# A change to a kernel

A Trainium2 kernel in raw Bass for eight cores. Each change is traced through the code before it is run; then its result is given, and at the end why.

## The inputs

From the reference program:

~~~python
kernel_name = 'mk_decoder_postln_d2_seqx_r8_44b737'
~~~

The reference program's inputs, by name, type and shape, before any split over the cores:

~~~text
x: float32 [32, 64, 256]
ctx_1024: float32 [32, 64, 128]
mask_BxS2_bf1: bool [32, 64]
L0_attn_Wq: float32 [256, 256]
L0_attn_Wk: float32 [16, 256]
L0_attn_Wv: float32 [16, 256]
L0_attn_Wo: float32 [256, 256]
L0_xattn_Wq: float32 [256, 2048]
L0_xattn_Wk: float32 [128, 2048]
L0_xattn_Wv: float32 [128, 2048]
L0_xattn_Wo: float32 [2048, 256]
L0_xattn_gq: float32 [128]
L0_xattn_gk: float32 [128]
L0_ffn_w_gate: int8 [256, 1024]
L0_ffn_w_up: int8 [256, 1024]
L0_ffn_w_down: int8 [1024, 256]
L0_ffn_s_gate: float32 [1024]
L0_ffn_s_up: float32 [1024]
L0_ffn_s_down: float32 [256]
L1_attn_Wq_c: float32 [256, 64]
L1_attn_Wq_up: float32 [64, 2048]
L1_attn_Wk: float32 [256, 128]
L1_attn_Wv: float32 [256, 128]
L1_attn_W_comp: float32 [4096, 128]
L1_attn_q_norm_w: float32 [128]
L1_attn_k_norm_w: float32 [128]
L1_attn_sink: float32 [16]
L1_attn_Wg: float32 [4, 512, 256]
L1_attn_Wo: float32 [1024, 256]
L1_xattn_Wq: float32 [256, 2048]
L1_xattn_Wk: float32 [128, 1024]
L1_xattn_Wv: float32 [128, 1024]
L1_xattn_Wo: float32 [2048, 256]
L1_ffn_wq_gate: int32 [704, 256]
L1_ffn_s_gate: float32 [704]
L1_ffn_wq_up: int32 [704, 256]
L1_ffn_s_up: float32 [704]
L1_ffn_wq_down: int32 [256, 704]
L1_ffn_s_down: float32 [256]
~~~

## The kernel

This version passes the check below. Parts that the changes do not touch are left out, as marked.

~~~python
from contextlib import ExitStack
import concourse.bass as bass
from concourse import mybir
F32 = mybir.dt.float32
BF16 = mybir.dt.bfloat16
F32R = mybir.dt.float32r
I32 = mybir.dt.int32
I8 = mybir.dt.int8
U8 = mybir.dt.uint8
ALU = mybir.AluOpType
ACT = mybir.ActivationFunctionType
AX = mybir.AxisListType
NCORES = 8
P = 128
B, T, D = 32, 64, 256
CB = B // NCORES
CN = CB * T
NT = CN // P
KD = D // P
H, HD = 16, 128
NP = H // 2
NU = H // 4
KV = 8
NB = 4
W1 = T + NB
NEG = -1e30
LN_EPS = 1e-5
FF0 = 1024 // P
# ... lines 29 to 35 stand in the diff
    early = [("k0", i) for i in range(8)] + turned0(0) + turned0(1)
    for p in range(NP):
        early += valued0(p) + turned0(p + 2)
# ... lines 39 to 50 stand in the diff
STEPS, STEP_AT = step_order()
class Order:
    def __init__(self, eng, sem):
        self.eng, self.sem, self.n = eng, sem, 0
    def count(self, ins):
        ins.then_inc(self.sem, 1)
        self.n += 1
        return self.n
    def then(self, ins):
        self.eng.wait_ge(self.sem, self.count(ins))
def build(nc, a, out):
    ctx = ExitStack()
    step_no = {name: n for name, (n, _, _) in STEP_AT.items()}
    with ctx:
        def sb(name, shape, dt=F32):
            return ctx.enter_context(nc.sbuf_tensor(name, shape, dt))
        def sem(name):
            return ctx.enter_context(nc.semaphore(name))
# ... lines 69 to 72 left out
        def view(region, at, *shape):
            n = 1
            for s in shape:
                n *= s
            v = region[:, at:at + n]
            if len(shape) == 2:
                v = v.rearrange("p (a b) -> p a b", b=shape[1])
            if len(shape) == 3:
                v = v.rearrange("p (a b c) -> p a b c", b=shape[1], c=shape[2])
            return v
        S1 = sb("S1", [P, 8192])
        S2, S2r = two_types("S2", 4096)
        S3 = sb("S3", [P, 8192])
        S4 = sb("S4", [P, 4096])
        S5 = sb("S5", [P, 4096])
        S6, S6r = two_types("S6", 6144)
        S7, S7r = two_types("S7", 6144)
# ... lines 90 to 96 stand in the diff
        PT = sb("PT", [P, 1024])
        OT = sb("OT", [P, 2048])
        HL, HLr = two_types("HL", 2048)
        small = sb("small", [P, 640])
        identb = sb("identb", [P, P], BF16)
# ... lines 102 to 110 left out
        sinkexp8 = sb("sinkexp8", [P, NU, 8])
# ... lines 112 to 117 left out
        mv = sb("mv", [P, NT, 2])
        std, rstd = sb("std", [P, NT]), sb("rstd", [P, NT])
        cks = sb("cks", [16, 4])
        eps5, eps6, eps6b, minus128 = (sb(n, [P, 1]) for n in ("eps5", "eps6", "eps6b", "minus128"))
        ps = ctx.enter_context(nc.psum_tensor("ps", [P, 8, 512], F32))
# ... lines 123 to 137 stand in the diff
        VO = S3[:].rearrange("p (q b n) -> p q b n", b=CB, n=D)
        kT0, comp_w, kT1 = view(S4, 0, H, CN), view(S4, 0, 16 * KD, HD), view(S4, 0, KV, CN)
        kraw, qT = view(S5, 0, NT, H, HD), view(S5, 0, H, CN)
        a0q_w, rot0, a0o_w = view(S6, 0, 2 * KD, D), view(S6, 1024, 2, D), view(S6, 1536, KD, D)
        k0T, q0T, v0bd = view(S6, 2048, CN), view(S6, 2304, 2, CN), view(S6, 2816, CB, 32)
        kbd, e0 = view(S6, 2944, CB, 8 * T), view(S6, 4992, 2, 8 * T)
        wg_w, wo_w = view(S6, 0, H, D), view(S6, 4096, 8, D)
        f1d = [view(S6r, 0, 6, D), view(S6r, 6 * D, 6, D)]
        W0 = S7r
        f0g_w, f0u_w, f0d_w = view(W0, 0, KD, 1024), view(W0, 2048, KD, 1024), view(W0, 4096, FF0, D)
        f1g = [view(S7r, 2 * KD * FF1P * s, KD, FF1P) for s in range(2)]
        f1u = [view(S7r, 2 * KD * FF1P * s + KD * FF1P, KD, FF1P) for s in range(2)]
# ... lines 150 to 155 stand in the diff
        raw0 = view(HL, 0, 1536).bitcast(I32)
        SQ = view(OT, 0, 2, 4, CN)
        silu_b = view(OT, 0, 2, CN)
# ... lines 159 to 173 left out
        (d_x, d_first, d_early, d_a0, d_a0o, d_xv, d_xq, d_const, d_f0, d_l1, d_l1o, d_up, d_comp, d_x1, d_kw, d_x1q, d_f1, d_ck, d_out) = (
            sem("d_" + n) for n in ("x", "first", "early", "a0", "a0o", "xv", "xq", "const", "f0", "l1", "l1o", "up", "comp", "x1", "kw",
                                    "x1q", "f1", "ck", "out"))
        d_xk, d_xo = [sem(f"d_xk{i}") for i in range(2)], [sem(f"d_xo{i}") for i in range(2)]
        v_own, a_own, g_own = sem("v_own"), sem("a_own"), sem("g_own")
        const_v, const_g, const_a = sem("const_v"), sem("const_g"), sem("const_a")
        step_mm, step_free = sem("step_mm"), {b: sem(f"step_free{b}") for b in (0, 1, 7)}
        xt_psum, xt_ready = sem("xt_psum"), sem("xt_ready")
        y_done, y_read, ln_var, ln_log, ln_std, ln_done = (sem(n) for n in ("y_done", "y_read", "ln_var", "ln_log", "ln_std", "ln_done"))
        a0_w, a0_qmm, a0_kmm, a0_vmm, a0_q, a0_k, a0_vbd, a0_kbd = (
# ... lines 184 to 190 stand in the diff
        f_xhi, f_xlo, f_mm, f_silu, f_hid, f_hhi, f_hlo, f_down = (
            [sem(f"f{i}_{n}") for i in range(2)] for n in ("xhi", "xlo", "mm", "silu", "hid", "hhi", "hlo", "down"))
        (l_qcmm, l_qc, l_kmm, l_kcp, l_vmm, l_ckmm, l_cksum, l_ksq, l_ksum, l_kln, l_krs, l_keys, l_v, l_ckss, l_ckln, l_ckrs, l_ckv, l_ckT) = (
            sem("l_" + n) for n in ("qcmm", "qc", "kmm", "kcp", "vmm", "ckmm", "cksum", "ksq", "ksum", "kln", "krs", "keys", "v", "ckss", "ckln",
# ... lines 195 to 197 left out
        def unit(n, *more):
            U = Unit()
            U.s_done, U.s_free, U.exp, U.p_ready, U.t_done, U.pt_ready, U.o_done = (
                sem(f"{n}_{w}") for w in ("s_done", "s_free", "exp", "p_ready", "t_done", "pt_ready", "o_done"))
            return U, [sem(f"{n}_{w}") for w in more]
        U0, (U0.v_done, U0.ot_v) = unit("sa0", "v_done", "ot_v")
        U1, (U1.z_ready,) = unit("xa0", "z_ready")
# ... lines 205 to 211 stand in the diff
            return ps[:, i, 0:n]
        def step_bank(*step):
            return STEP_AT[step][1]
        def wait_copied(eng, *step):
            _, b, use = STEP_AT[step]
            eng.wait_ge(step_free[b], use)
# ... lines 218 to 220 left out
        def _(sp):
            def load(dst, src, s):
                sp.dma_start(dst, src).then_inc(s, 16)
# ... lines 224 to 232 left out
            load(X[:].rearrange("p t d -> p (t d)"), a["x"], d_x)
            load(late[:], a["late"], d_const)
            load(vmask8[:].rearrange("p t k -> p (t k)"), a["mask"], d_const)
            load(S2[:], a["x0_q"], d_xq)
            load(raw0, a["f0"], d_f0)
# ... lines 238 to 244 stand in the diff
            load(S2[:], a["x1_q"], d_x1q)
            sp.wait_ge(U1.s_done, NU)
            load(S4[:], a["l1_comp"], d_comp)
            sp.wait_ge(y_done, 3)
            load(kwB, a["kw_row"].partition_broadcast(16), d_kw)
            sp.wait_ge(l_ckv, 1)
            for b in range(CB):
                sp.dma_start(vals[T:W1, b, :], ckv[NB * b:NB * b + NB, :]).then_inc(d_ck, 16)
            sp.wait_ge(step_mm, step_no["v1", NP - 1, 1] + 1)
# ... lines 254 to 262 left out
        def _(g):
# ... lines 264 to 270 left out
            for b in range(CB):
                g.tensor_tensor(kbd[:, b, :].rearrange("p (h k) -> p h k", k=T),
                                k0T[:, b * T:(b + 1) * T].unsqueeze(1).broadcast_to([P, 8, T]),
                                headmask.unsqueeze(2).broadcast_to([P, 8, T]), ALU.mult).then_inc(a0_kbd, 1)
            for i in range(8):
# ... lines 276 to 278 left out
                g.tensor_tensor(ksq[:, i, :], raw, raw, ALU.mult).then_inc(k_sq, 1)
            g.wait_ge(d_f0, 16)
            for c in range(N_F0):
                cut = slice(768 * c, 768 * c + 768)
                g.tensor_copy(W0[:, cut], raw0.bitcast(I8)[:, cut]).then_inc(f0_cvt, 1)
            g.wait_ge(k_rs, 1)
            for i in range(8):
                t, q = i % 2, i // 2
# ... lines 287 to 297 stand in the diff
                g.tensor_tensor(x1q_lo[:, :, cut], x1q_w[:, :, cut], x1q_hi[:, :, cut].bitcast(F32), ALU.subtract).then_inc(q1_wlo, 1)
            for n, (w, src, p, at) in enumerate(f1_parts):
                g.wait_ge(f1_hi, n + 1)
                lo, hi = w[1][(p,) + at], w[0][(p,) + at].bitcast(F32)
# ... lines 302 to 309 left out
            for w in f1g + f1u:
                g.tensor_scalar(w[:, :, FF1N:FF1P], ones[:].rearrange("p (k n) -> p k n", k=KD), 0.0, None, ALU.mult).then_inc(f1_cvt, 1)
        @block.tensor
        def _(pe):
            mm = pe.matmul
            issued = []
            def step(*name):
                n = len(issued)
                assert STEPS[n] == name, (STEPS[n], name)
                issued.append(name)
                _, b, use = STEP_AT[name]
                if use >= 2:
                    pe.wait_ge(step_free[b], use - 1)
                return b
# ... lines 324 to 329 left out
            def cross_keys0(i):
# ... lines 331 to 336 left out
                mm(bank(b), ctxT[:, t * P:(t + 1) * P], xk_w[:, q * 512:(q + 1) * 512], start=True, stop=True).then_inc(step_mm, 1)
# ... lines 338 to 349 left out
            def values_out(vo, p, half, o_w, slot, shared):
                b = step(vo, p, half)
                wait_copied(pe, "vt" + vo[1], slot)
                for j in range(2):
                    for l in range(2):
                        s = 2 * half + j
                        x = VT[:, slot % 2, (p % 2 if shared else l) * CN + s * T:(p % 2 if shared else l) * CN + (s + 1) * T]
                        last = mm(ps[64 * l:64 * l + 64, b, j * D:(j + 1) * D], x, o_w[:, 2 * p + l, :], start=True, stop=True,
                                  skip_group_check=True)
                last.then_inc(step_mm, 1)
# ... lines 360 to 374 left out
            def values1_pair(p):
                for half in range(2):
                    values_out("v1", p, half, x1o_w, p // 2, True)
            def keys1(i):
# ... lines 379 to 381 left out
                last.then_inc(step_mm, 1)
            def queries(name, i, w):
                b = step(name, i)
                for l in range(2):
                    h = 2 * i + l
                    for k in range(KD):
                        last = mm(ps[:, b, l * CN:(l + 1) * CN], w[:, k, h * HD:(h + 1) * HD], XT[:, k, :], start=k == 0, stop=k == 1,
                                  skip_group_check=True)
                last.then_inc(step_mm, 1)
# ... lines 391 to 396 stand in the diff
                last.then_inc(q_sum, 1)
            def query_scales(n):
                pe.wait_ge(r_row, n + 1)
# ... lines 400 to 402 left out
            def score(U, u, b, w, keys, masked=False):
                if masked:
                    mm(bank(b), identb[:], vmaskb[:].rearrange("p q t l k -> p (q t l k)"), start=True, stop=False, skip_group_check=True)
                for q in range(2):
                    for t in range(NT):
                        for l in range(2):
                            h = 4 * u + 2 * q + l
                            for j in range(2):
                                s = 2 * t + j
                                if w == T:
                                    o = ps[64 * j:64 * j + 64, b, ((q * NT + t) * 2 + l) * T:((q * NT + t) * 2 + l + 1) * T]
                                else:
                                    o = ps[64 * j:64 * j + 64, b + q, (t * 2 + l) * W1:(t * 2 + l + 1) * W1]
                                last = mm(o, qT[:, h, s * T:(s + 1) * T], keys(h, s), start=not masked, stop=True, skip_group_check=True)
                last.then_inc(U.s_done, 1)
# ... lines 418 to 425 left out
            def weigh_pairs(U, L, u):
                pe.wait_ge(U.pt_ready, u + 1)
                if u == 0:
                    pe.wait_ge(y_read, L + 1)
                for q in range(2):
                    for t in range(NT):
                        for j in range(2):
                            last = mm(ps[64 * j:64 * j + 64, 6, t * D:(t + 1) * D], PTx[:, u % 2, q, t, j * T:(j + 1) * T],
                                      VO[:, 2 * u + q, 2 * t + j, :], start=u == 0 and q == 0 and t == 0, stop=u == NU - 1 and q == 1,
                                      skip_group_check=True)
# ... lines 436 to 463 left out
            for i in range(2):
                for k in range(KD):
                    last = mm(ps[:, 5, i * CN:(i + 1) * CN], a0q_w[:, k, i * P:(i + 1) * P], XT[:, k, :], start=k == 0, stop=k == 1,
                              skip_group_check=True)
# ... lines 468 to 477 left out
            for u in range(4):
# ... lines 479 to 494 left out
                if u == 0:
                    pe.wait_ge(d_a0o, 16)
                last = mm(Yp[:, t, :], OT0[:, u % 2, :], a0o_w[:, hf, :], start=u == 0, stop=hf == 1, skip_group_check=True)
                last.then_inc(y_done if u == 3 else U0.o_done, 1)
            for i in range(8):
                cross_keysT0(i)
            wait_copied(pe, *max((n for n in STEPS if step_bank(*n) == 7), key=STEPS.index))
            transposes(1)
            pe.wait_ge(xt_ready, 1)
            pe.wait_ge(d_xq, 16)
            def score1(u):
                for i in (2 * u, 2 * u + 1):
                    wait_copied(pe, "q0", i)
# ... lines 508 to 537 left out
            def ffn(i, weights):
# ... lines 539 to 544 left out
                for j in range(nj + 2):
# ... lines 546 to 556 left out
                    if j >= 2:
                        q, m = j - 2, sizes[j - 2]
                        pe.wait_ge(f_hhi[i], q + 1)
                        if q == 0:
                            pe.wait_ge(y_read, L + 1)
                        for n, (h, w) in enumerate(downs):
                            if h is h_lo:
                                pe.wait_ge(f_hlo[i], q + 1)
                            for t in range(NT):
                                last = mm(Yp[:, t, :], h[0:m, q % 2, t * P:(t + 1) * P], w[2][0:m, q, :],
                                          start=n == 0 and q == 0 and t == 0, stop=n == len(downs) - 1 and q == nj - 1,
                                          skip_group_check=True)
# ... lines 569 to 572 left out
            for p in (2, 3):
                values1_pair(p)
            transposes(3)
            turned1(3)
            values1_pair(4)
# ... lines 578 to 596 stand in the diff
                    m4, k = divmod(n, KD)
                    for g in range(4):
                        m = 4 * m4 + g
                        last = mm(ps[32 * g:32 * g + 16, 5, 0:HD], XT[:, k, m:CN:16], comp_w[:, KD * m + k, :], start=n == 0,
                                  stop=n == 4 * KD - 1, skip_group_check=True)
                last.then_inc(l_ckmm, 1)
            def values3():
                for b in range(CB):
                    for k in range(KD):
                        last = mm(ps[0:64, 4, b * P:(b + 1) * P], XT[:, k, b * T:(b + 1) * T], v1_w[:, k, :], start=k == 0, stop=k == 1,
                                  skip_group_check=True)
# ... lines 608 to 636 stand in the diff
                pe.wait_ge(U3.ot_a, u + 1)
# ... lines 638 to 643 stand in the diff
                    for h in range(4):
                        last = mm(ps[:, 7, half * CN:(half + 1) * CN], wg_w[:, 4 * u + h, half * P:(half + 1) * P], OTu[:, u % 2, :, h, :],
                                  start=h == 0, stop=h == 3, skip_group_check=True)
                last.then_inc(g_mm, 1)
            def project(u):
                pe.wait_ge(g_cp, u + 1)
                if u == 0:
                    pe.wait_ge(y_read, 4)
                for half in range(KD):
                    for t in range(NT):
# ... lines 654 to 662 stand in the diff
                    for t in range(NT):
                        for l in range(2):
                            last = pe.transpose(ps[0:W1, 4 + q, (t * 2 + l) * P:(t * 2 + l + 1) * P], E[:, u % 2, (q * NT + t) * 2 + l, :], ident)
                last.then_inc(U3.t_done, 1)
                if u >= 1:
                    group_product(u - 1)
# ... lines 669 to 676 stand in the diff
                        last = mm(o, vals[0:W1, 2 * t + j, :], PTl[0:W1, :, t, :, j * T:(j + 1) * T], start=True, stop=True,
                                  skip_group_check=True)
                last.then_inc(U3.v_done, 1)
                if u + 2 < NU:
# ... lines 681 to 688 left out
            def score4(u):
                for i in (2 * u, 2 * u + 1):
                    wait_copied(pe, "q1", i)
# ... lines 692 to 694 left out
            for i in range(NP):
# ... lines 696 to 708 left out
                last.then_inc(step_mm, 1)
# ... lines 710 to 730 left out
        def _(act):
            act_ = act.activation
            def step_copy(dst, step):
                n, b, _ = STEP_AT[step]
                act.wait_ge(step_mm, n + 1)
                act_(dst, bank(b), ACT.Copy).then_inc(step_free[b], 1)
# ... lines 737 to 744 left out
            def values_copy(vo, p, half):
                step_copy(VO[:, p, 2 * half:2 * half + 2, :].rearrange("p b n -> p (b n)"), (vo, p, half))
# ... lines 747 to 752 left out
            def exp0(u):
                act.wait_ge(U0.s_free, u + 1)
                act_(e0[:, u % 2, :], e0[:, u % 2, :], ACT.Exp, scale=0.25).then_inc(U0.exp, 1)
# ... lines 756 to 761 left out
            act_(q0T.rearrange("p a n -> p (a n)"), bank(5), ACT.Copy).then_inc(a0_q, 1)
# ... lines 763 to 768 left out
            for u in range(4):
# ... lines 770 to 772 left out
                act_(PT0, bank(3), ACT.Copy).then_inc(U0.pt_ready, 1)
# ... lines 774 to 779 left out
                if u == 2:
                    act.wait_ge(k_red, 8)
                    act_(kss[:], kss[:], ACT.Ln, scale=1.0 / HD, bias=eps5[:, 0:1]).then_inc(k_ln, 1)
                    act.wait_ge(k_ln, 1)
                    act_(krs0[:], kss[:], ACT.Exp, scale=-0.5).then_inc(k_rs, 1)
            def turned_keys(i):
                n, b, _ = STEP_AT["kt0", i]
                act.wait_ge(step_mm, n + 1)
                act_(kT0[:, 2 * i:2 * i + 2, :].rearrange("p h n -> p (h n)"), bank(b), ACT.Copy, scale=gqk_c).then_inc(step_free[b], 1)
            act.wait_ge(const_v, 2)
            for i in range(2):
                turned_keys(i)
            ln_rstd(0)
            for i in range(2, 8, 2):
# ... lines 794 to 801 stand in the diff
            def exp_pairs(U, u):
                act.wait_ge(U.z_ready if U is U1 else U.s_free, u + 1)
                act_(E64[:, u % 2], E64[:, u % 2], ACT.Exp, scale=HD ** -0.5).then_inc(U.exp, 1)
            def turned_pairs(U, u):
# ... lines 806 to 808 left out
                act_(PTx[:, u % 2].rearrange("p q t m -> p (q t m)"), bank(2 + u % 2), ACT.Copy).then_inc(U.pt_ready, 1)
# ... lines 810 to 830 left out
            def ffn(i, sg, xt_no, L):
# ... lines 832 to 836 left out
                act_(x_hi.rearrange("p k n -> p (k n)"), bank(7), ACT.Copy).then_inc(f_xhi[i], 1)
                for j in range(nj + 1):
                    if j < nj:
# ... lines 840 to 843 left out
                        act_(silu_b[0:m, j % 2, :], ps[0:m, 2 + j % 2, 0:CN], ACT.Silu, scale=sg[0:m, j:j + 1]).then_inc(f_silu[i], 1)
                    if j >= 1:
# ... lines 846 to 849 left out
                        act_(h_hi[0:m, (j - 1) % 2, :], silu_b[0:m, (j - 1) % 2, :], ACT.Copy).then_inc(f_hhi[i], 1)
# ... lines 851 to 854 left out
            for step_ in (("v1", 2, 0), ("v1", 2, 1), ("v1", 3, 1)):
                values_copy(*step_)
            xt_copy(3)
# ... lines 858 to 889 stand in the diff
                sw = E[:, u % 2, :, 0:T]
                act_(sw, sw, ACT.Tanh, scale=1.0 / 50.0).then_inc(U3.tanh, 1)
                act.wait_ge(U3.tanh, u + 1)
                for q in range(2):
                    for l in range(2):
                        h = 4 * u + 2 * q + l
                        x = E[:, u % 2, 4 * q:4 * q + 4, 0:T].rearrange("p (t l) k -> p l t k", l=2)[:, l]
                        act_(x, x, ACT.Exp, scale=50.0, bias=sinkneg[:, h:h + 1]).then_inc(U3.exp, 1)
                act.wait_ge(U3.cz, u + 1)
# ... lines 899 to 905 stand in the diff
                    act.wait_ge(U3.v_done, u)
                act_(PT[0:W1, :].rearrange("p (q m) -> p q m", q=2), ps[0:W1, 4:6, :], ACT.Copy).then_inc(U3.pt_ready, 1)
                act.wait_ge(U3.v_done, u + 1)
                if u >= 2:
                    act.wait_ge(U3.o_done, u - 1)
                act_(OTu[:, u % 2, 1].rearrange("p h m -> p (h m)"), bank(1), ACT.Copy).then_inc(U3.ot_a, 1)
                if u + 2 < NU:
# ... lines 913 to 919 stand in the diff
                act.wait_ge(d_f1, 32)
                part = f1_f32[:, 1024 * u:1024 * u + 1024]
                act_(part, part.bitcast(I32), ACT.Identity, bias=minus128[:, 0:1]).then_inc(f1_int, 1)
            act_(f1_tail[0:64], f1_tail[0:64].bitcast(I32), ACT.Identity, bias=minus128[0:64, 0:1]).then_inc(f1_int, 1)
# ... lines 924 to 929 left out
            act_(x_hi.rearrange("p k n -> p (k n)"), bank(7), ACT.Copy).then_inc(q1_xhi, 1)
# ... lines 931 to 936 left out
            def ffn1_high(u):
                if u == 0:
                    act.wait_ge(f1_int, 5)
                for w, src, p, at in f1_parts[u:u + 1]:
                    act_(w[0][(p,) + at], src, ACT.Copy).then_inc(f1_hi, 1)
# ... lines 942 to 951 left out
        def _(v):
            order = Order(v, v_own)
            tt, ts_, red = v.tensor_tensor, v.tensor_scalar, v.tensor_reduce
            def layer_norm(L, scale_row=None):
                v.wait_ge(y_done, L + 1)
                if scale_row is None:
                    tt(Y[:], Yp, X[:], ALU.add).then_inc(y_read, 1)
# ... lines 959 to 975 left out
            def step_wait(step):
                v.wait_ge(step_mm, step_no[step] + 1)
                return step_bank(*step)
            def values_copy(vo, p, half):
                b = step_wait((vo, p, half))
                v.tensor_copy(VO[:, p, 2 * half:2 * half + 2, :].rearrange("p b n -> p (b n)"), bank(b)).then_inc(step_free[b], 1)
# ... lines 982 to 992 left out
            for j in range(2):
                cp = v.tensor_copy(v0bd[64 * j:64 * j + 64, :, 16 * j:16 * j + 16],
# ... lines 995 to 1021 left out
            def sinks():
                order.then(ts_(sinkneg[:], sinkB, 0.0, -1.0, ALU.max, ALU.mult))
                order.then(tt(sinkexp[:], sinkB, sinkneg[:], ALU.add))
                for t in range(NT):
                    pick_t = lambda x: x[:].rearrange("p u (q t l) -> p (u q) t l", q=2, t=NT)[:, :, t, :]
                    order.then(v.tensor_copy(pick_t(sink8), sinkB.rearrange("p (q l) -> p q l", l=2)))
                    cp = v.tensor_copy(pick_t(sinkexp8), sinkexp[:].rearrange("p (q l) -> p q l", l=2))
# ... lines 1029 to 1096 left out
            def query_scales(n):
                units = (slice(0, NU // 2), slice(NU // 2, NU), slice(0, NU))[n]
                v.wait_ge(r_T, n + 1)
                for t in range(NT):
                    cp = v.tensor_copy(rq[:].rearrange("p u (q t l) -> p u q t l", q=2, t=NT)[:, units, :, t, :],
# ... lines 1102 to 1132 left out
            def ffn(i, su, xt_no):
# ... lines 1134 to 1138 left out
                for j in range(nj + 1):
                    if j < nj:
                        m = sizes[j]
                        v.wait_ge(f_silu[i], j + 1)
                        v.scalar_tensor_tensor(out=silu_b[0:m, j % 2, :], in0=ps[0:m, 4 + j % 2, 0:CN], scalar=su[0:m, j:j + 1],
                                               in1=silu_b[0:m, j % 2, :], op0=ALU.mult, op1=ALU.mult).then_inc(f_hid[i], 1)
                    if j >= 1:
                        m = sizes[j - 1]
                        v.wait_ge(f_hhi[i], j)
                        tt(h_lo[0:m, (j - 1) % 2, :], silu_b[0:m, (j - 1) % 2, :], h_hi[0:m, (j - 1) % 2, :].bitcast(F32),
                           ALU.subtract).then_inc(f_hlo[i], 1)
            ffn(0, su0, 2)
# ... lines 1151 to 1160 stand in the diff
            tt(r3(l1t2[0:32, :]), r3(ps[32:64, 3, 0:CN]), sinb[32:64], ALU.mult)
# ... lines 1162 to 1176 stand in the diff
                add = tt(ckt, ckt, ps[32 * g:32 * g + 16, 5, 0:HD], ALU.add)
# ... lines 1178 to 1199 stand in the diff
                v.wait_ge(U3.v_done, u + 1)
                if u >= 2:
                    v.wait_ge(U3.o_done, u - 1)
                v.tensor_copy(OTu[:, u % 2, 0].rearrange("p h m -> p (h m)"), bank(0)).then_inc(U3.ot_v, 1)
            def front3(u):
                e = E[:, u % 2]
                v.wait_ge(U3.s_done, u + 1)
                if u >= 2:
                    v.wait_ge(U3.t_done, u - 1)
                tt(e.rearrange("p (q g) k -> p q g k", q=2), ps[:, score_bank3(u):score_bank3(u) + 2, 0:4 * W1].rearrange("p q (g k) -> p q g k", k=W1),
                   rq[:, u, :].rearrange("p (q g) -> p q g", q=2).unsqueeze(3).broadcast_to([P, 2, 4, W1]), ALU.mult).then_inc(U3.s_free, 1)
            def compressed3(u):
                e = E[:, u % 2]
                v.wait_ge(U3.s_free, u + 1)
# ... lines 1214 to 1217 left out
                tt(c, c, over(mx[:], NB + 1), ALU.subtract).then_inc(U3.cz, 1)
            def back3(u):
                e, sw, c = E[:, u % 2], E[:, u % 2, :, 0:T], cb[:, u % 2]
                v.wait_ge(U3.exp, 4 * u + 4)
                order.then(tt(sw, sw, keep.unsqueeze(1).broadcast_to([P, 8, T]), ALU.mult))
                summed = order.count(red(sm[:], sw, AX.X, ALU.add))
                v.wait_ge(U3.cexp, u + 1)
# ... lines 1225 to 1234 left out
                tt(sw, sw, over(rs[:], T), ALU.mult).then_inc(U3.p_ready, 1)
            def group_copy(u):
                v.wait_ge(g_mm, u + 1)
                if u >= 2:
                    v.wait_ge(U3.o_done, u - 1)
                v.tensor_copy(VT[:, u % 2, :], bank(7)).then_inc(g_cp, 1)
# ... lines 1241 to 1246 stand in the diff
            for u in range(NU):
                if u >= 1:
                    group_copy(u - 1)
                if u + 1 < NU:
# ... lines 1251 to 1258 left out
            tt(x_lo.rearrange("p k n -> p (k n)"), bank(7), x_hi.rearrange("p k n -> p (k n)").bitcast(F32), ALU.subtract).then_inc(q1_xlo, 1)
# ... lines 1260 to 1269 left out
def tables():
# ... lines 1271 to 1274 left out
    key = np.arange(T)
# ... lines 1276 to 1294 left out
def layouts(i):
    import numpy as np
    g = {k: np.asarray(v) for k, v in i.items()}
    straight = np.array([0, 2, 4, 6, 1, 3, 5, 7, 8, 10, 12, 14, 9, 11, 13, 15])
    partner = np.array([1, 3, 5, 7, 0, 2, 4, 6, 9, 11, 13, 15, 8, 10, 12, 14])
    heads = 16 * np.arange(H)[:, None]
    qT, kT = g["L0_attn_Wq"].T, g["L0_attn_Wk"].T
    f = np.float32
    c = tables()
    def folded(w):
        return w.reshape(-1, P, w.shape[1]).transpose(1, 0, 2).reshape(P, -1)
    def columns(x):
        y = np.zeros(-(-x.size // P) * P, f)
        y[:x.size] = x.reshape(-1)
# ... lines 1309 to 1319 stand in the diff
        "a0_o": folded(g["L0_attn_Wo"].T),
        "x0_q": folded(g["L0_xattn_Wq"]), "x0_k": g["L0_xattn_Wk"], "x0_v": g["L0_xattn_Wv"], "x0_o": folded(g["L0_xattn_Wo"]),
# ... lines 1322 to 1332 stand in the diff
        "x1_q": folded(g["L1_xattn_Wq"]), "x1": side(g["L1_xattn_Wv"], folded(g["L1_xattn_Wo"]), g["L1_xattn_Wk"]),
        "f1": side(folded(g["L1_ffn_wq_gate"].T), folded(g["L1_ffn_wq_up"].T), folded(g["L1_ffn_wq_down"].T[:640])),
        "f1_tail": g["L1_ffn_wq_down"].T[640:],
# ... lines 1336 to 1355 left out
~~~

## The check

Each version is built for the chip and then run in the instruction-level simulator with its race detector on. The run must end, and the outputs must be finite and agree with the reference within bounds. A version can fail by a data race, a semaphore race, a deadlock, NaN or inf, wrong values, a read of memory that it has not written, or a refusal by the build. The simulator fills memory that was never written with NaN and refuses most reads of bytes that still belong to an earlier tile.

## Change 1, to the kernel above

~~~diff
--- before.py
+++ after.py
@@ -29,7 +29,7 @@
 FF1_SIZES = [128] * 5 + [64]
 FF1N = 704
 FF1P = 6 * P
-BESIDE = {2: ("v1", 5, 0), 3: ("v1", 5, 1), 4: ("v1", 6, 0), 5: ("v1", 6, 1)}
+BESIDE = {1: ("v1", 5, 0), 2: ("v1", 5, 1)}
 def step_order():
     both = (0, 1)
     turned0, valued0 = (lambda p: [("vt0", p)] if p < NP else []), (lambda p: [("v0", p, j) for j in both])
@@ -39,12 +39,15 @@
     turned1, valued1 = (lambda g: [("vt1", g)]), (lambda g: [("v1", p, j) for p in (2 * g, 2 * g + 1) for j in both])
     late = [("kt0", i) for i in range(8)] + [("q0", i) for i in range(NP)]
     late += turned1(0) + turned1(1) + valued1(0) + turned1(2) + valued1(1) + turned1(3) + valued1(2)[0:2]
-    for i in range(NP):
-        late += [("ql", i)] + ([BESIDE[i]] if i in BESIDE else [])
-    late += valued1(3)[2:4] + [("k1", i) for i in range(4)] + [("q1", i) for i in range(NP)]
-    steps, uses, at = early + late, {}, {}
+    rope = []
+    for u in range(NU):
+        rope += [("qr", u), ("qp", u), ("qn", u)] + ([BESIDE[u]] if u in BESIDE else [])
+    rope += valued1(3)
+    rest = [("k1", i) for i in range(4)] + [("q1", i) for i in range(NP)]
+    steps, uses, at = early + late + rope + rest, {}, {}
+    threes = {name: (0, 1, 7)[n % 3] for n, name in enumerate(rope)}
     for n, name in enumerate(steps):
-        b = (0, 1, 7)[n % 3] if n < len(early) else n % 2
+        b = threes[name] if name in threes else (0, 1, 7)[n % 3] if n < len(early) else n % 2
         uses[b] = uses.get(b, 0) + 1
         at[name] = (n, b, uses[b])
     return steps, at
@@ -90,7 +93,7 @@
         X = sb("X", [P, NT, D])
         first = sb("first", [P, 800])
         early = sb("early", [P, 456])
-        late = sb("late", [P, 764])
+        late = sb("late", [P, 828])
         Y = sb("Y", [P, NT, D])
         VT = sb("VT", [P, 2, 2 * CN])
         Eflat = sb("E", [P, 2 * 8 * W1])
@@ -123,15 +126,15 @@
         XT, a0k_w, a0v_w = view(first, 0, KD, CN), view(first, 512, KD, P), view(first, 768, KD, 16)
         ident, causal, headmask, ctxT = view(early, 0, P), view(early, P, T), view(early, 192, 8), view(early, 200, CN)
         keep, blockmask, cols = view(late, 0, T), view(late, 64, NB), view(late, 68, 40)
-        cos1, sin1 = view(late, 108, T)[0:64], view(late, 172, T)[0:64]
-        sd0, sd1, sinkB = view(late, 236, D), view(late, 492, D), view(late, 748, H)
+        cos1, sin1, turn1 = view(late, 108, T), view(late, 172, T)[0:64], view(late, 236, T)
+        sd0, sd1, sinkB = view(late, 300, D), view(late, 556, D), view(late, 812, H)
         HI, LO = view(HLr, 0, 1024), view(HLr, 1024, 1024)
         gq_c, gk_c, gqk_c = cols[:, 0:1], cols[:, 1:2], cols[:, 2:3]
         qw_c, kw_c, qkw_c = cols[:, 3:4], cols[:, 4:5], cols[:, 5:6]
         sg0, su0 = cols[:, 6:14], cols[:, 14:22]
         sg1, su1 = cols[:, 22:28], cols[:, 28:34]
         xk_w, xv_w, xo_w = view(S1, 0, H * HD), view(S1, 2048, H, HD), view(S1, 4096, H, D)
-        x1v_w, x1o_w, x1k_w, up_w = view(S1, 0, KV, HD), view(S1, 1024, H, D), view(S1, 5120, KV, HD), view(S1, 6144, H, HD)
+        x1v_w, x1o_w, x1k_w, up_w = view(S1, 0, KV, HD), view(S1, 1024, H, D), view(S1, 5120, KV, HD), view(S1, 6144, NU, 4, P)
         f1_f32, f1_tail = view(S1, 0, 4096), view(S1, 4096, D)
         xq_w = x1q_w = view(S2, 0, KD, H * HD)
         x1q_lo = view(S2r, 0, KD, H * HD)
@@ -150,6 +153,7 @@
         qcT, keysT, vals = view(S7, 0, CN), view(S7, 256, CB, W1), view(S7, 528, CB, HD)
         l1t1, l1t2, l1k = (view(S7, 1040 + CN * j, CN) for j in range(3))
         rotA, rotB = view(S7, 1808, 2, 2 * CN), view(S7, 2832, 2, 2 * CN)
+        keysS = view(S7, 5136, CB, W1)
         x1q_hi = view(S7r, 1040, KD, H * HD)
         ckv, ckt, kwB = view(S7, 3856, HD)[0:16], view(S7, 3984, HD)[0:16], view(S7, 4112, HD)[0:16]
         cq_w, k1_w, v1_w = view(small, 0, KD, 64), view(small, 128, KD, HD), view(small, 384, KD, HD)
@@ -184,7 +188,7 @@
             sem("a0_" + n) for n in ("w", "qmm", "kmm", "vmm", "q", "k", "vbd", "kbd"))
         k_sq, k_red, k_ln, k_rs, k_norm = (sem("k_" + n) for n in ("sq", "red", "ln", "rs", "norm"))
         q_sq, q_sum, r_ln, r_row, r_T, r_rq = (sem(n) for n in ("q_sq", "q_sum", "r_ln", "r_row", "r_T", "r_rq"))
-        rot_half, rot_done = sem("rot_half"), sem("rot_done")
+        rope_done = sem("rope_done")
         f0_cvt, f1_cvt, f1_hi, f1_int = (sem(n) for n in ("f0_cvt", "f1_cvt", "f1_hi", "f1_int"))
         q1_whi, q1_wlo, q1_xhi, q1_xlo = (sem("q1_" + n) for n in ("whi", "wlo", "xhi", "xlo"))
         g_mm, g_cp = sem("g_mm"), sem("g_cp")
@@ -205,7 +209,7 @@
         U3, (U3.tanh, U3.cz, U3.cexp, U3.v_done, U3.ot_a, U3.ot_v) = unit("sa1", "tanh", "cz", "cexp", "v_done", "ot_a", "ot_v")
         U4, _ = unit("xa1")
         def scale_bank(n):
-            return (3, 7, 7)[n]
+            return (3, 7, 6)[n]
         def score_bank3(u):
             return 4 if u == 1 else 2
         def bank(i, n=512):
@@ -238,7 +242,7 @@
             load(small[:], a["l1"], d_l1)
             sp.wait_ge(step_mm, step_no["v0", NP - 1, 1] + 1)
             load(view(S1, 0, 6144), a["x1"], d_x1)
-            load(up_w[0:64], a["l1_up"].rearrange("p (h n) -> p h n", n=HD), d_up)
+            load(view(S1, 6144, 2048), a["l1_up"], d_up)
             sp.wait_ge(y_done, 1)
             load(view(S6, 0, 6144), a["l1_o"], d_l1o)
             sp.wait_ge(step_mm, step_no["q0", NP - 1] + 1)
@@ -287,11 +291,6 @@
                 raw = kraw[:, t, 4 * q:4 * q + 4, :]
                 g.tensor_tensor(raw, raw, krs0[:, t, 4 * q:4 * q + 4].unsqueeze(2).broadcast_to([P, 4, HD]),
                                 ALU.mult).then_inc(k_norm, 1)
-            for i in range(NP):
-                g.wait_ge(rot_half, i + 1)
-                g.wait_ge(q_sq, NP + i + 1)
-                g.tensor_tensor(qT[0:64, 2 * i:2 * i + 2, :].rearrange("p h n -> p (h n)"), rotA[0:64, i % 2, :], rotB[0:64, i % 2, :],
-                                ALU.add).then_inc(rot_done, 1)
             for c in range(NU):
                 cut = slice(512 * c, 512 * c + 512)
                 g.wait_ge(q1_whi, c + 1)
@@ -391,6 +390,8 @@
             def square_sums(n, u):
                 first, last_, b = ((0, 1, scale_bank(0)), (2, 3, scale_bank(1)))[u // 2] if n == 0 else (0, NU - 1, scale_bank(2))
                 pe.wait_ge(q_sq, NP * n + 2 * u + 2)
+                if n == 1 and u == 0:
+                    pe.wait_ge(y_read, 4)
                 for g in range(4):
                     last = mm(ps[32 * g:32 * g + 32, b, 0:CN], pick[:, 32 - u:64 - u], SQ[:, u % 2, g, :], start=u == first, stop=u == last_,
                               skip_group_check=True)
@@ -578,19 +579,21 @@
             pe.wait_ge(xt_ready, 2)
             pe.wait_ge(d_l1, 16)
             for k in range(KD):
-                last = mm(ps[0:64, 2, 0:CN], cq_w[:, k, :], XT[:, k, :], start=k == 0, stop=k == 1)
+                for j in range(2):
+                    last = mm(ps[64 * j:64 * j + 64, 2, 0:CN], cq_w[:, k, :], XT[:, k, :], start=k == 0, stop=k == 1, skip_group_check=True)
             last.then_inc(l_qcmm, 1)
             for k in range(KD):
                 last = mm(ps[:, 3, 0:CN], k1_w[:, k, :], XT[:, k, :], start=k == 0, stop=k == 1)
             last.then_inc(l_kmm, 1)
             def score3(u):
-                pe.wait_ge(rot_done, 2 * u + 2)
+                pe.wait_ge(rope_done, 2 * u + 2)
+                wait_copied(pe, "qn", u)
                 if u == 0:
-                    pe.wait_ge(l_keys, 2)
+                    pe.wait_ge(l_keys, 4)
                     pe.wait_ge(l_v, 1)
                 if u >= 2:
                     pe.wait_ge(U3.s_free, u)
-                score(U3, u, score_bank3(u), W1, lambda h, s: keysT[:, s, :])
+                score(U3, u, score_bank3(u), W1, lambda h, s: (keysT, keysS)[h // 2 % 2][:, s, :])
             def compressed():
                 pe.wait_ge(d_comp, 16)
                 for n in range(4 * KD):
@@ -608,29 +611,37 @@
                 last.then_inc(l_vmm, 1)
                 pe.wait_ge(l_ksq, 1)
                 mm(ps[:, 2, 0:CN], ones[:], l1k, start=True, stop=True).then_inc(l_ksum, 1)
+            def rope_pair(u):
+                qr, qp = step("qr", u), step("qp", u)
+                for a in range(2):
+                    first = mm(ps[:, qr, a * CN:(a + 1) * CN], up_w[0:64, u, a, :], qcT[0:64, :], start=True, stop=True, skip_group_check=True)
+                    second = mm(ps[:, qp, a * CN:(a + 1) * CN], up_w[64:P, u, a, :], qcT[64:P, :], start=True, stop=True, skip_group_check=True)
+                first.then_inc(step_mm, 1)
+                second.then_inc(step_mm, 1)
+            def plain(u):
+                qn = step("qn", u)
+                for a in range(2):
+                    last = mm(ps[:, qn, a * CN:(a + 1) * CN], up_w[0:64, u, 2 + a, :], qcT[0:64, :], start=True, stop=True, skip_group_check=True)
+                last.then_inc(step_mm, 1)
+            compressed()
             pe.wait_ge(l_qc, 1)
             pe.wait_ge(d_up, 16)
-            for i in range(NP):
-                b = step("ql", i)
-                for l in range(2):
-                    last = mm(ps[:, b, l * CN:(l + 1) * CN], up_w[0:64, 2 * i + l, :], qcT[0:64, :], start=True, stop=True,
-                              skip_group_check=True)
-                last.then_inc(step_mm, 1)
-                if i == 0:
-                    compressed()
-                if i == 1:
+            for u in range(NU):
+                rope_pair(u)
+                plain(u)
+                if u in BESIDE:
+                    _, p, half = BESIDE[u]
+                    values_out("v1", p, half, x1o_w, p // 2, True)
+                if u == 0:
                     values3()
-                if i == 4:
+                if u == 1:
                     pe.wait_ge(l_ckv, 1)
                     pe.wait_ge(l_kcp, 1)
                     pe.transpose(ps[:, 3, 0:16], ckv, ident[0:16, 0:16]).then_inc(l_ckT, 1)
-                if i in BESIDE:
-                    _, p, half = BESIDE[i]
-                    values_out("v1", p, half, x1o_w, p // 2, True)
-                if i >= 2 and i % 2 == 0:
-                    square_sums(1, i // 2 - 1)
-                if i in (6, 7):
-                    score3(i - 6)
+                if u >= 1:
+                    square_sums(1, u - 1)
+            score3(0)
+            score3(1)
             square_sums(1, NU - 1)
             def group_product(u):
                 pe.wait_ge(U3.ot_v, u + 1)
@@ -638,6 +649,7 @@
                 if u == 0:
                     pe.wait_ge(d_l1o, 16)
                     pe.wait_ge(r_rq, 3)
+                    wait_copied(pe, "v1", NP - 1, 1)
                 else:
                     pe.wait_ge(g_cp, u)
                 for half in range(KD):
@@ -654,9 +666,10 @@
                         last = mm(Yp[:, t, :], VT[:, u % 2, half * CN + t * P:half * CN + (t + 1) * P], wo_w[:, KD * u + half, :],
                                   start=u == 0 and half == 0 and t == 0, stop=u == NU - 1 and half == KD - 1, skip_group_check=True)
                 last.then_inc(y_done if u == NU - 1 else U3.o_done, 1)
-            values_out("v1", NP - 1, 0, x1o_w, (NP - 1) // 2, True)
+            values_out("v1", NP - 2, 0, x1o_w, (NP - 2) // 2, True)
             query_scales(2)
-            values_out("v1", NP - 1, 1, x1o_w, (NP - 1) // 2, True)
+            values_out("v1", NP - 2, 1, x1o_w, (NP - 2) // 2, True)
+            values1_pair(NP - 1)
             for u in range(NU):
                 pe.wait_ge(U3.p_ready, u + 1)
                 for q in range(2):
@@ -669,8 +682,8 @@
                 pe.wait_ge(U3.pt_ready, u + 1)
                 if u == 0:
                     pe.wait_ge(d_ck, 16 * CB)
-                    for half in range(2):
-                        wait_copied(pe, "v1", NP - 1, half)
+                    wait_copied(pe, "v1", NP - 2, 1)
+                    wait_copied(pe, "v1", NP - 1, 0)
                 for t in range(NT):
                     for j in range(2):
                         o = bank(t).rearrange("p (q l m) -> p q l m", q=2, l=2)[:, :, :, j * T:(j + 1) * T]
@@ -794,8 +807,12 @@
                 turned_keys(i)
             xt_copy(1)
             def squares(n, i):
-                wait_copied(act, ("q0", "ql")[n], i)
                 u, half = divmod(i, 2)
+                if n == 0:
+                    wait_copied(act, "q0", i)
+                else:
+                    act.wait_ge(rope_done, i + 1)
+                    wait_copied(act, "qn", u)
                 if u >= 2:
                     act.wait_ge(q_sum, NU * n + u - 1)
                 act_(SQ[:, u % 2, 2 * half:2 * half + 2, :], qT[:, 2 * i:2 * i + 2, :], ACT.Square).then_inc(q_sq, 1)
@@ -858,32 +875,36 @@
             turned1(3)
             values_copy("v1", 4, 1)
             act.wait_ge(l_qcmm, 1)
-            act_(qcT[0:64, :], ps[0:64, 2, 0:CN], ACT.Copy).then_inc(l_qc, 1)
-            def query_copy(i):
-                step_copy(qT[:, 2 * i:2 * i + 2, :].rearrange("p h n -> p (h n)"), ("ql", i))
-            query_copy(0)
+            act_(qcT, ps[:, 2, 0:CN], ACT.Copy).then_inc(l_qc, 1)
+            def plain_copy(u):
+                n, b, _ = STEP_AT["qn", u]
+                act.wait_ge(step_mm, n + 1)
+                for q, rows in ((0, slice(64, P)), (1, slice(0, 64))):
+                    h = 4 * u + 2 * q
+                    cp = act_(qT[rows, h:h + 2, :].rearrange("p h n -> p (h n)"), ps[rows, b, :], ACT.Copy)
+                cp.then_inc(step_free[b], 1)
             act.wait_ge(l_kcp, 1)
             act_(l1k, ps[:, 3, 0:CN], ACT.Square).then_inc(l_ksq, 1)
-            squares(1, 0)
-            act.wait_ge(const_v, 3)
-            act_(sinkexp8[:], sinkexp8[:], ACT.Exp).then_inc(const_a, 1)
-            query_copy(1)
-            squares(1, 1)
+            plain_copy(0)
             act.wait_ge(l_cksum, 1)
             act_(ckv, ckt, ACT.Square, accum_out=cks[:, 0:1]).then_inc(l_ckss, 1)
             act.wait_ge(l_ckss, 1)
             act_(cks[:, 1:2], cks[:, 0:1], ACT.Ln, scale=1.0 / HD, bias=eps6[0:16, 0:1]).then_inc(l_ckln, 1)
             act.wait_ge(l_ckln, 1)
             act_(cks[:, 2:3], cks[:, 1:2], ACT.Exp, scale=-0.5).then_inc(l_ckrs, 1)
+            act.wait_ge(const_v, 3)
+            act_(sinkexp8[:], sinkexp8[:], ACT.Exp).then_inc(const_a, 1)
             act.wait_ge(l_ksum, 1)
             act_(l1k, ps[:, 2, 0:CN], ACT.Ln, scale=1.0 / HD, bias=eps6[:, 0:1]).then_inc(l_kln, 1)
             act.wait_ge(l_kln, 1)
             act_(l1k, l1k, ACT.Exp, scale=-0.5).then_inc(l_krs, 1)
-            for i in range(2, NP):
-                query_copy(i)
-                if i in BESIDE:
-                    values_copy(*BESIDE[i])
-                squares(1, i)
+            for u in range(NU):
+                if u + 1 < NU:
+                    plain_copy(u + 1)
+                for i in (2 * u, 2 * u + 1):
+                    squares(1, i)
+                if u + 1 in BESIDE:
+                    values_copy(*BESIDE[u + 1])
             q_scales(2, 1.0, eps6b[:, 0:1])
             def exp3(u):
                 act.wait_ge(U3.s_free, u + 1)
@@ -899,7 +920,7 @@
                 act_(cb[:, u % 2], cb[:, u % 2], ACT.Exp).then_inc(U3.cexp, 1)
             for u in range(2):
                 exp3(u)
-            values_copy("v1", 7, 1)
+                values_copy("v1", 6 + u, 1)
             for u in range(NU):
                 act.wait_ge(U3.t_done, u + 1)
                 if u >= 1:
@@ -913,7 +934,7 @@
                     exp3(u + 2)
                 if u == 0:
                     act.wait_ge(d_x1q, 16)
-                    act.wait_ge(rot_done, NP)
+                    act.wait_ge(rope_done, NP)
                     act.wait_ge(d_ck, 16 * CB)
                 cut = slice(512 * u, 512 * u + 512)
                 act_(x1q_hi[:, :, cut], x1q_w[:, :, cut], ACT.Copy).then_inc(q1_whi, 1)
@@ -1151,10 +1172,10 @@
             layer_norm(2, sd0)
             for p in range(3, 5):
                 values_copy("v1", p, 0)
-            cosb = cos1.unsqueeze(1).broadcast_to([64, CB, T])
+            cosb = cos1[0:64].unsqueeze(1).broadcast_to([64, CB, T])
             sinb = sin1.unsqueeze(1).broadcast_to([64, CB, T])
-            cosq = cos1.unsqueeze(1).broadcast_to([64, 2 * CB, T])
-            sinq = sin1.unsqueeze(1).broadcast_to([64, 2 * CB, T])
+            cosq = cos1.unsqueeze(1).broadcast_to([P, 2 * CB, T])
+            turnq = turn1.unsqueeze(1).broadcast_to([P, 2 * CB, T])
             r3 = lambda x: x.rearrange("p (b t) -> p b t", t=T)
             v.wait_ge(l_kmm, 1)
             tt(r3(l1t1[0:64, :]), r3(ps[0:64, 3, 0:CN]), cosb, ALU.mult)
@@ -1162,15 +1183,19 @@
             order.then(tt(r3(l1t2[32:64, :]), r3(ps[0:32, 3, 0:CN]), sinb[0:32], ALU.mult))
             v.tensor_copy(l1t1[64:P, :], ps[64:P, 3, 0:CN]).then_inc(l_kcp, 1)
             order.then(tt(l1t1[0:64, :], l1t1[0:64, :], l1t2[0:64, :], ALU.add))
-            def rotate(i):
-                wait_copied(v, "ql", i)
-                if i >= 2:
-                    v.wait_ge(rot_done, i - 1)
-                q = qT[:, 2 * i:2 * i + 2, :].rearrange("p h n -> p (h n)")
-                tt(r3(rotA[0:64, i % 2, :]), r3(q[0:64]), cosq, ALU.mult)
-                tt(r3(rotB[0:32, i % 2, :]), r3(q[32:64]), sinq[32:64], ALU.mult)
-                tt(r3(rotB[32:64, i % 2, :]), r3(q[0:32]), sinq[0:32], ALU.mult).then_inc(rot_half, 1)
-            rotate(0)
+            def rotate(u):
+                b = step_wait(("qr", u))
+                straight = tt(r3(rotA[:, u % 2, :]), r3(bank(b)), cosq, ALU.mult)
+                straight.then_inc(step_free[b], 1)
+                b = step_wait(("qp", u))
+                crossed = tt(r3(rotB[:, u % 2, :]), r3(bank(b)), turnq, ALU.mult)
+                crossed.then_inc(step_free[b], 1)
+                wait_copied(v, "qr", u)
+                wait_copied(v, "qp", u)
+                for q, rows in ((0, slice(0, 64)), (1, slice(64, P))):
+                    h = 4 * u + 2 * q
+                    tt(qT[rows, h:h + 2, :].rearrange("p h n -> p (h n)"), rotA[rows, u % 2, :], rotB[rows, u % 2, :],
+                       ALU.add).then_inc(rope_done, 1)
             v.wait_ge(l_ckmm, 1)
             order.then(v.tensor_copy(ckt, ps[0:16, 5, 0:HD]))
             for g in range(1, 4):
@@ -1178,22 +1203,24 @@
                 if g < 3:
                     order.then(add)
             add.then_inc(l_cksum, 1)
-            rotate(1)
+            rotate(0)
             v.wait_ge(l_vmm, 1)
             v.tensor_copy(vals[0:T, :, :].rearrange("p b n -> p (b n)"), ps[0:T, 4, :]).then_inc(l_v, 1)
             v.wait_ge(l_ckrs, 1)
             v.wait_ge(d_kw, 16)
             v.scalar_tensor_tensor(out=ckv, in0=ckt, scalar=cks[:, 2:3], in1=kwB, op0=ALU.mult, op1=ALU.mult).then_inc(l_ckv, 1)
-            rotate(2)
+            rotate(1)
             v.wait_ge(l_krs, 1)
             v.wait_ge(l_kcp, 1)
             v.scalar_tensor_tensor(out=keysT[:, :, 0:T], in0=r3(l1t1), scalar=qkw_c, in1=r3(l1k), op0=ALU.mult,
                                    op1=ALU.mult).then_inc(l_keys, 1)
-            for i in range(3, NP):
-                rotate(i)
-                if i == 5:
-                    v.wait_ge(l_ckT, 1)
-                    ts_(keysT[:, :, T:W1], ps[:, 3, 0:16].rearrange("p (b n) -> p b n", n=NB), qw_c, None, ALU.mult).then_inc(l_keys, 1)
+            rotate(2)
+            v.wait_ge(l_ckT, 1)
+            ts_(keysT[:, :, T:W1], ps[:, 3, 0:16].rearrange("p (b n) -> p b n", n=NB), qw_c, None, ALU.mult).then_inc(l_keys, 1)
+            v.wait_ge(l_keys, 2)
+            for lower, upper in ((slice(0, 64), slice(64, P)), (slice(64, P), slice(0, 64))):
+                v.tensor_copy(keysS[lower], keysT[upper]).then_inc(l_keys, 1)
+            rotate(3)
             query_scales(2)
             v.wait_ge(const_a, 1)
             def out_copy3(u):
@@ -1241,6 +1268,7 @@
             front3(0)
             compressed3(0)
             front3(1)
+            values_copy("v1", 6, 0)
             back3(0)
             compressed3(1)
             values_copy("v1", 7, 0)
@@ -1309,11 +1337,18 @@
         return y.reshape(-1, P).T
     def padded(w):
         return np.concatenate([w, np.zeros((P - w.shape[0], w.shape[1]), f)], 0)
+    def twice(w):
+        return np.concatenate([w, w], 0)
     def everywhere(x):
         return np.broadcast_to(x.reshape(1, -1), (P, x.size))
     words = lambda x: np.ascontiguousarray(x).view(np.int32)
     gap = np.zeros((P, 1), f)
     side = lambda *parts: np.concatenate(parts, 1)
+    up4 = g["L1_attn_Wq_up"].reshape(64, NU, 2, 2, HD)
+    turned = np.r_[32:64, 0:32]
+    up = np.stack([np.concatenate([up4[:, :, 0, a][..., d], up4[:, :, 1, a][..., d]], 2) for d in (np.r_[0:64], turned) for a in range(2)], 2)
+    plain = np.stack([np.concatenate([up4[:, :, 1, a][..., 64:], up4[:, :, 0, a][..., 64:]], 2) for a in range(2)], 2)
+    up = np.concatenate([up[:, :, 0:2], plain, up[:, :, 2:4]], 2)
     a0_q = np.concatenate([qT[:, (heads + straight).ravel()], qT[:, (heads + partner).ravel()]], 0)
     shared = {
         "a0_qrot": side(folded(a0_q), everywhere(c["cos0"]), everywhere(c["sin0"])),
@@ -1322,11 +1357,11 @@
         "late": side(c["keep"], c["blockmask"], columns(g["L0_xattn_gq"]), columns(g["L0_xattn_gk"]), gap,
                      columns(g["L1_attn_q_norm_w"]), columns(g["L1_attn_k_norm_w"]), gap, columns(g["L0_ffn_s_gate"]),
                      columns(g["L0_ffn_s_up"]), columns(g["L1_ffn_s_gate"]), columns(g["L1_ffn_s_up"]), np.zeros((P, 6), f),
-                     padded(c["cos1"]), padded(c["sin1"]), everywhere(g["L0_ffn_s_down"]), everywhere(g["L1_ffn_s_down"]),
+                     twice(c["cos1"]), padded(c["sin1"]), twice(-c["sin1"]), everywhere(g["L0_ffn_s_down"]), everywhere(g["L1_ffn_s_down"]),
                      everywhere(g["L1_attn_sink"])),
         "f0": side(folded(words(g["L0_ffn_w_gate"])), folded(words(g["L0_ffn_w_up"])), folded(words(g["L0_ffn_w_down"]))),
         "l1": side(folded(g["L1_attn_Wq_c"]), folded(g["L1_attn_Wk"]), folded(g["L1_attn_Wv"])),
-        "l1_up": g["L1_attn_Wq_up"],
+        "l1_up": np.concatenate([up[:, :, [0, 1, 2, 3]], up[:, :, [4, 5, 2, 3]]], 0).reshape(P, -1),
         "l1_comp": folded(g["L1_attn_W_comp"]),
         "kw_row": g["L1_attn_k_norm_w"].reshape(-1),
         "l1_o": side(folded(g["L1_attn_Wg"].reshape(H * HD, D)), folded(g["L1_attn_Wo"])),
~~~

### Trace

1. Hunks in order.
 - BESIDE, step_order: "ql" steps are replaced by "qr", "qp", "qn". Rope steps cycle banks 0, 1, 7.
 - late grows 764→828 columns; turn1 is new at 236; sd0, sd1, sinkB move.
 - up_w becomes view(S1, 6144, NU, 4, P), and l1_up is loaded over 128 partitions.
 - keysS is new at S7 5136.
 - rot_half and rot_done are replaced by rope_done.
 - scale_bank(2) moves from bank 7 to 6.
 - The gpsimd rotation adds are removed.
 - square_sums gains a y_read wait.
 - PE: doubled qc product, score3, rope_pair, plain, new issue order, wait_copied before banks 7, 0, 1.
 - ACT: squares, full qcT copy, plain_copy, value copies.
 - Vector: rotate, keysS copies, values_copy 6,0.
 - Host: up, twice, late and l1_up layouts.

2. Step table. early has 8 "k0" + 2 "vt0" + 16 "v0" + 6 "vt0" = 32 steps. Bank 7 takes n = 2, 5, ..., 29, which is 10 uses. late keeps n % 2, so banks 0 and 1 only. rope has 12 + 2 + 4 = 18 names: qr0, qp0, qn0 on 0, 1, 7; qr1, qp1, qn1 on 0, 1, 7; v1(5,0) on 0; qr2 1, qp2 7, qn2 0; v1(5,1) 1; qr3 7, qp3 0, qn3 1; then v1(6,0) 7, (6,1) 0, (7,0) 1, (7,1) 7. Bank 7 gains qn0, qn1, qp2, qr3, v1(6,0), v1(7,1) as uses 11 to 16. The old tail had 8 + 4 + 2 = 14 steps, so the parity of "k1" and "q1" does not move.

3. Who else consults the table by bank 7? One unchanged PE line, after the cross_keysT0 loop: `wait_copied(pe, *max((n for n in STEPS if step_bank(*n) == 7), key=STEPS.index))`, followed by `transposes(1)`. Before the change, bank 7 occurred only among early steps, so max picked the last early one and the wait was for step_free[7] >= 10. Now max picks ("v1", 7, 1), and wait_copied does `eng.wait_ge(step_free[b], use)` with use = 16.

4. Can step_free[7] reach 16 there? Its increments are the copies out of bank 7, each of which waits `step_mm` for its own step. Uses 11 to 16 are PE steps qn0 to v1(7,1), issued on the same PE queue far later: after transposes(1), score1, ffn and the l1 products. qn0's copy is `act.wait_ge(step_mm, n + 1)` in plain_copy, which needs a matmul the PE has not reached. The vector's `crossed.then_inc(step_free[b], 1)` likewise waits step_wait(("qp", u)). So the count stops at 10 and PE stands at 16 for ever. No hunk touches that line: the PE hunks run from 391 and then from 578, with the line in between near 500. The stall holds on every schedule.

5. The host layout, would it be right? up4 indexes [64, u, q, a, dim]. After the concatenation the six slots are straight ×2, plain ×2, turned ×2. l1_up puts 0,1,2,3 on partitions 0–63 and 4,5,2,3 on 64–127. rope_pair reads `up_w[64:P, u, a, :]`, turned, with qcT[64:P], which the full-height ACT copy fills. qr rows 0–63 carry heads 4u+a and rows 64–127 heads 4u+2+a. rotate stores q=0 in rows 0:64 and q=1 in 64:P; plain_copy fills the complementary halves. Heads with q=1 are half-swapped, and `(keysT, keysS)[h // 2 % 2]` selects swapped keys. Consistent. The turn1 = -sin1 sign needs sin1's halves to be opposite; the table lines are left out.

6. late widths: 64+4+40+64+64+64+256+256+16 = 828, matching the view offsets 236, 300, 556, 812.

7. keysS occupies S7 5136–5408; x1q_hi ends at 1040+4096 = 5136, so they abut. f0d_w there was read by ffn 0, ahead of y_done 3, which layer_norm(2) awaits before the vector writes keysS. The later f1 writers are mostly left out.

8. Does x1q_hi overwrite rotA or rotB early? `act.wait_ge(rope_done, NP)` needs 8, and rotate gives 2 per u over 4 trips: 8, after the last add. That closes it.

9. Bank 6 for the sums: the new `pe.wait_ge(y_read, 4)` matches project's own wait for the bank. project follows group_product, which waits `r_rq` 3, so the scales have been read before Yp starts again. The exact columns of query_scales are left out.

10. Rope's own ring, were the PE to get there: qr1 waits qr0's vector copy; v1(5,0) waits qr1 in bank 0; v1(7,1) waits v1(6,0), copied by the vector after front3(1), which needs only score3(1) and the scales. square_sums(1,3) needs q_sq 16, from ACT after rope_done 8. No second cycle appears. The row tiles 0–63 and 64–127 of qr and qp write different banks, so the row-tile hazard that the Trainium skill gives under PSUM does not arise there.

11. Weighing: data placement and the new waits look sound in the printed lines. The unchanged wait selected by max over bank 7 becomes a wait for the PE's own later steps: 16 wanted, 10 available, before transposes(1). It is met first and is certain. The forecast is a hang on the PE, with the other engines stopping behind it.

Verdict before the run: it deadlocks (chance of passing: 3 in 100).

### Result

The version deadlocked.

~~~text
DeadlockException: Deadlock detected!
simulate(): machine quiescent with 27 timeline(s) still parked — deadlock:
  core 0 I-137: parked on SemWait { wait: SyncWait { sync_type: semaphore, id: 165, ant_name: Some("q1_whi"), wait_mode: sem_ge_imm, wait_value: Some(1), wait_reg: None }, receive_overhead_ns: 35 }
  core 0 I-1722: parked on SemWait { wait: SyncWait { sync_type: semaphore, id: 133, ant_name: Some("xt_psum"), wait_mode: sem_ge_imm, wait_value: Some(1), wait_reg: None }, receive_overhead_ns: 8 }
[cut]
~~~

## Trying a fix

Steps 3 and 4 of the trace found it. The message's `xt_psum` wait for 1 is likely for `transposes(1)`, behind the PE's wait for 16 with 10 available; `q1_whi` 1 is Pool's first wait for later ACT copies. The wait must select only steps already in `issued`.

~~~diff
--- before.py
+++ after.py
@@ -500,5 +500,5 @@
             for i in range(8):
                 cross_keysT0(i)
-            wait_copied(pe, *max((n for n in STEPS if step_bank(*n) == 7), key=STEPS.index))
+            wait_copied(pe, *max((n for n in issued if step_bank(*n) == 7), key=STEPS.index))
             transposes(1)
             pe.wait_ge(xt_ready, 1)
~~~

At that line `issued` ends before the rope steps, so the last bank 7 step is again the tenth use and its copy needs nothing later. The rope ring then runs for the first time: its bank uses and the `q_sq` and `rope_done` counts close by recount. What remains is a race on the reused S7 columns, the left-out bank use of `query_scales`, or a slip in the new layout. A pass is more likely than not. Chance of passing: 76 in 100.

The patched version passed the check.

The pass confirms that selecting from `issued` ends the stall and that the rope ring, now run, holds together; the reused S7 columns, `query_scales` and the layout raised no fault in the simulator, and the patched version was not run on a chip. The patch cures the fault, adds no order and gives up no overlap or part of the change. Tying `xt_psum` to `transposes(1)` rested on left-out lines, as its "likely" says.

## Why change 1 failed

A wait placed in an engine's queue ahead of that engine's own instructions, when only those can lead to the increments it still lacks, cannot pass; this rule follows from the order of one queue. Before the change the same line was safe because late steps alternated over banks 0 and 1 only, which left bank 7 to early steps. A chip would hang too (not run), since the Trainium skill's page "Debugging Trainium Hangs" counts unsatisfiable semaphore waits as a cause.

The trace in hindsight. The forecast was right. Steps 2 to 4 decided it, and recounted they hold. Step 5's sign of `turn1`, step 7's later f1 writers and step 9's columns rested on left-out lines. The patched version keeps all of them and passes, so the check now settles these doubts, along with step 10's claim of no second cycle, for the simulator.

To carry over. When a change gives later steps a bank that only earlier steps used, look for lines that search the whole step table by bank, and recompute which step and count each wait now asks for against what that engine has issued by then.
